# A change to a kernel

A Trainium2 kernel in raw Bass. Each change is traced through the code before it is run; then its result is given, and at the end why.

## The inputs

From the reference program:

~~~python
kernel_name = 'mk_seq_preln_d2_jaxref_r8_30d22e'
~~~

The reference program's inputs, by name, type and shape:

~~~text
L0_attn_x: float32 [8, 512, 128]
L0_attn_W_pe: float32 [8, 62]
L0_attn_b_pe: float32 [62]
L0_attn_stt_energy: float32 [1, 16, 1, 31]
L0_attn_W_fc: float32 [128, 128]
L0_attn_gamma: float32 [128]
L0_attn_beta: float32 [128]
L0_ffn_w_gate: float32 [352, 128]
L0_ffn_w_up: float32 [352, 128]
L0_ffn_w_down: float32 [128, 352]
L1_attn_qkv_w: float32 [128, 384]
L1_attn_qkv_b: float32 [384]
L1_attn_qn_scale: float32 [8]
L1_attn_qn_bias: float32 [8]
L1_attn_kn_scale: float32 [8]
L1_attn_kn_bias: float32 [8]
L1_attn_ttt_gate: float32 [128, 512]
L1_attn_ttt_val: float32 [128, 512]
L1_attn_ttt_proj: float32 [512, 128]
L1_attn_proj_w: float32 [128, 128]
L1_attn_proj_b: float32 [128]
L1_ffn_Wg: float32 [128, 8]
L1_ffn_bg: float32 [8]
L1_ffn_W1: float32 [8, 128, 512]
L1_ffn_b1: float32 [8, 512]
L1_ffn_W2: float32 [8, 512, 128]
L1_ffn_b2: float32 [8, 128]
~~~

## The kernel

This version passes the check below. Parts that the changes do not touch are left out, as marked.

~~~python
from contextlib import ExitStack
import numpy as np
import concourse.bass as bass
from concourse import mybir
F32 = mybir.dt.float32
I32 = mybir.dt.int32
BF16 = mybir.dt.bfloat16
U32 = mybir.dt.uint32
ALU = mybir.AluOpType
ACT = mybir.ActivationFunctionType
AX = mybir.AxisListType
P = 128
# ... lines 13 to 15 left out
        self.sem, self.unit, self.credit = sem, unit, credit
    def at(self, count):
        return count * self.unit + self.credit * self.unit
    def again(self, total):
        return Signal(self.sem, self.unit, self.credit + total)
def build(nc, L0_attn_x, L0_attn_W_pe, L0_attn_b_pe, L0_attn_stt_energy, L0_attn_W_fc, L0_attn_gamma,
# ... lines 22 to 25 left out
    NB, L, D = L0_attn_x.shape
    T = NB * L
    NT = T // P
    TPB = L // P
    K = L0_attn_stt_energy.shape[-1]
    H = L0_attn_stt_energy.shape[1]
    HD = D // H
# ... lines 33 to 38 left out
    with ExitStack() as ctx:
        def sb(name, *shape, dt=F32):
            return ctx.enter_context(nc.sbuf_tensor(name, list(shape), dt))
        def signal(name, unit=1, credit=0):
# ... lines 43 to 47 left out
        banks = ctx.enter_context(nc.psum_tensor("banks", [P, 8, 512], F32))
        bank = [banks[:, i, :] for i in range(8)]
        X = sb("X", P, NT, D)
        XN = sb("XN", P, NT, D)
        ident = sb("ident", P, P)
        ones = sb("ones", P, P)
# ... lines 54 to 163 left out
        band_turned = signal("band_turned")
        conv_mm = signal("conv_mm")
# ... lines 166 to 179 left out
        FI = L0_ffn_w_gate.shape[0]
        FC = -(-FI // P)
        FP = FC * P
# ... lines 183 to 185 left out
        hq = view(o4, 2, TPB, FP)
        o4 += 2 * TPB * FP
        hqT = view(o4, 2, FP)
        o4 += 2 * FP
        xq = view(o4, 2, L)
        xqT = view(o4 + 2 * L, 2, L)
        o4 += 4 * L
        silu = view(o4, 2, FI)
        o4 += 2 * FI
        WNc = sb("WNc", P, 3 * FC, P)
        q_tmp = view(o4, 6, QN)
# ... lines 197 to 202 stand in the diff
        wn_in = signal("wn_in", 16)
        wq_ready = signal("wq_ready")
        wqT_mm = signal("wqT_mm")
        wqT_ready = signal("wqT_ready")
        hq_zero = signal("hq_zero")
        xq_ready = signal("xq_ready", credit=2)
        xqT_mm = signal("xqT_mm", credit=2)
        xqT_ready = signal("xqT_ready", credit=2)
        gu_mm = signal("gu_mm", credit=5)
        silu_ready = signal("silu_ready")
        h_ready = signal("h_ready", credit=2)
# ... lines 214 to 220 left out
        h_level = prod_ready.again(NB * NG)
        gate_mm = averaged.again(NB)
        XT, GATE4, UP4, HT, DOWN = 0, 1, (2, 3), 4, 5
        SMALL = 2.0 ** 22
        hqT_mm = signal("hqT_mm", credit=5)
        hqT_ready = signal("hqT_ready", credit=2)
        down_tile = signal("down_tile", credit=2)
        x2_ready = signal("x2_ready", credit=2)
        HID = L1_attn_ttt_gate.shape[1]
        HC = HID // P
        NH2 = 2 * H
        QK = view(0, NT, 2 * D)
        NE = L1_ffn_W1.shape[0]
# ... lines 234 to 247 left out
        tiled4 = view(o5, 4, P)
        o5 += 4 * P
        affine = sb("affine", P, 4)
        wide_made = wq_ready.again(1)
        affine_mm = wqT_mm.again(1)
        affine_ready = wqT_ready.again(3)
# ... lines 254 to 257 left out
        b_qkv = sb("b_qkv", P, 3 * D + NE)
        w_router = w_qkv[:, 3 * D:]
        router_sums = band_turned.again(NB * NG)
        router_made = conv_mm.again(NB * NG)
# ... lines 262 to 265 left out
        q_scale, q_bias, k_scale, k_bias = (sb(n, P, HD) for n in ("q_scale", "q_bias", "k_scale", "k_bias"))
# ... lines 267 to 298 left out
        Wp_ = sb("ttt_proj_w", P, HC, D)
        WpT = sb("ttt_proj_wT", P, HID)
# ... lines 301 to 333 left out
        wpT_ready = signal("wpT_ready")
# ... lines 335 to 361 left out
        w_rt = sb("w_rt", P, NE)
# ... lines 363 to 368 left out
        before = sb("before", P, P)
# ... lines 370 to 442 left out
        PIECES = [(4 * q, min(4 * q + 4, CT)) for q in range(3)]
# ... lines 444 to 462 left out
        def layernorm_stats(src, n0, n1):
            for n in range(n0, n1):
                nc.vector.bn_stats(stats[:, n, :], src[:, n, :]).then_inc(ln["stats"].sem, ln["stats"].unit)
# ... lines 466 to 468 left out
        LOTS = [(0, 28), (0, 16), (28, 32), (16, 32), (0, 24), (24, 32)]
        GN_FIRST, LN_FIRST, GN_LAST, LN_LAST, LN3_FIRST, LN3_LAST = range(6)
        assert NT == 32 and NB == 8
        def layernorm_ve(dve, r, eps, n0=0, n1=NT):
# ... lines 473 to 477 left out
            v.tensor_tensor(t0, mean_e, mean_o, ALU.add).then_inc(ln["step"].sem, ln["step"].unit)
            dve.wait_ge(ln["step"].sem, ln["step"].at(base + 1))
            v.tensor_tensor(t1, mean_e, mean_o, ALU.subtract).then_inc(ln["step"].sem, ln["step"].unit)
            dve.wait_ge(ln["step"].sem, ln["step"].at(base + 2))
            v.tensor_tensor(t2, m2_e, m2_o, ALU.add).then_inc(ln["step"].sem, ln["step"].unit)
            dve.wait_ge(ln["step"].sem, ln["step"].at(base + 3))
            v.scalar_tensor_tensor(t3, t1, 0.25, t1, ALU.mult, ALU.mult).then_inc(ln["step"].sem, ln["step"].unit)
            dve.wait_ge(ln["step"].sem, ln["step"].at(base + 4))
            v.tensor_scalar(mu, t0, 0.5, None, ALU.mult).then_inc(ln["step"].sem, ln["step"].unit)
            dve.wait_ge(ln["step"].sem, ln["step"].at(base + 5))
            v.scalar_tensor_tensor(t1, t2, 1.0 / D, t3, ALU.mult, ALU.add).then_inc(ln["step"].sem, ln["step"].unit)
            dve.wait_ge(ln["step"].sem, ln["step"].at(base + 6))
            v.tensor_scalar(v_e, t1, eps, None, ALU.add).then_inc(ln["ve"].sem, ln["ve"].unit)
        def layernorm_inv(dve, r, n0=0, n1=NT):
# ... lines 492 to 495 left out
            v.reciprocal(t0, root).then_inc(ln["step"].sem, ln["step"].unit)
            dve.wait_ge(ln["step"].sem, ln["step"].at(base + 7))
            v.tensor_tensor(t1, t0, t0, ALU.mult).then_inc(ln["step"].sem, ln["step"].unit)
            dve.wait_ge(ln["step"].sem, ln["step"].at(base + 8))
            v.tensor_tensor(t2, t1, v_e, ALU.mult).then_inc(ln["step"].sem, ln["step"].unit)
            dve.wait_ge(ln["step"].sem, ln["step"].at(base + 9))
            v.tensor_scalar(t1, t2, -0.5, 1.5, ALU.mult, ALU.add).then_inc(ln["step"].sem, ln["step"].unit)
            dve.wait_ge(ln["step"].sem, ln["step"].at(base + 10))
            v.tensor_tensor(inv_, t1, t0, ALU.mult).then_inc(ln["step"].sem, ln["step"].unit)
            dve.wait_ge(ln["step"].sem, ln["step"].at(base + 11))
        def lot_ve(dve, lot, n_stats):
            n0, n1 = LOTS[lot]
# ... lines 508 to 514 left out
            v.tensor_tensor(t0, mean_e, mean_o, ALU.add).then_inc(ln["step"].sem, ln["step"].unit)
            v.tensor_tensor(t1, mean_e, mean_o, ALU.subtract).then_inc(ln["step"].sem, ln["step"].unit)
            v.tensor_tensor(t2, m2_e, m2_o, ALU.add).then_inc(ln["step"].sem, ln["step"].unit)
            dve.wait_ge(ln["step"].sem, ln["step"].at(base + 3))
            v.tensor_scalar(mu, t0, 0.5, None, ALU.mult).then_inc(ln["step"].sem, ln["step"].unit)
            v.scalar_tensor_tensor(t3, t1, 0.25, t1, ALU.mult, ALU.mult).then_inc(ln["step"].sem, ln["step"].unit)
            dve.wait_ge(ln["step"].sem, ln["step"].at(base + 5))
            v.scalar_tensor_tensor(t0, t2, 1.0 / D, t3, ALU.mult, ALU.add).then_inc(ln["step"].sem, ln["step"].unit)
            dve.wait_ge(ln["step"].sem, ln["step"].at(base + 6))
            v.tensor_scalar(v_e, t0, eps, None, ALU.add).then_inc(ln["ve"].sem, ln["ve"].unit)
        def lot_root(act, lot):
            n0, n1 = LOTS[lot]
            act.wait_ge(ln["ve"].sem, ln["ve"].at(3 + lot))
            nc.scalar.activation(std[:, n0:n1], ve[:, n0:n1], ACT.Sqrt).then_inc(ln["std"].sem, ln["std"].unit)
        def lot_rstd(dve, lot):
            n0, n1 = LOTS[lot]
# ... lines 531 to 538 left out
                v.reciprocal(t0, root).then_inc(ln["step"].sem, ln["step"].unit)
                dve.wait_ge(ln["step"].sem, ln["step"].at(base + 7))
            v.tensor_tensor(t1, t0, t0, ALU.mult).then_inc(ln["step"].sem, ln["step"].unit)
            dve.wait_ge(ln["step"].sem, ln["step"].at(base + 8))
            v.tensor_tensor(t2, t1, v_e, ALU.mult).then_inc(ln["step"].sem, ln["step"].unit)
            dve.wait_ge(ln["step"].sem, ln["step"].at(base + 9))
            v.tensor_scalar(t1, t2, -0.5, 1.5, ALU.mult, ALU.add).then_inc(ln["step"].sem, ln["step"].unit)
            dve.wait_ge(ln["step"].sem, ln["step"].at(base + 10))
            v.tensor_tensor(r, t1, t0, ALU.mult).then_inc(ln["step"].sem, ln["step"].unit)
            dve.wait_ge(ln["step"].sem, ln["step"].at(base + 11))
            v.scalar_tensor_tensor(sh, mu, -1.0, r, ALU.mult, ALU.mult).then_inc(shift_ready.sem, shift_ready.unit)
        def layernorm_shift(n0=0, n1=NT):
            nc.vector.scalar_tensor_tensor(shift[:, n0:n1], mean[:, n0:n1], -1.0, rstd[:, n0:n1], ALU.mult, ALU.mult).then_inc(shift_ready.sem, shift_ready.unit)
# ... lines 552 to 560 left out
        def layernorm_root(act, r, n0=0, n1=NT):
            act.wait_ge(ln["ve"].sem, ln["ve"].at(CHAIN_OF[r]))
            nc.scalar.activation(std[:, n0:n1], ve[:, n0:n1], ACT.Sqrt).then_inc(ln["std"].sem, ln["std"].unit)
        WQ = w_tmp[:, 0, :].rearrange("p (a b) -> p a b", b=P)
        def weight_levels(dve, part):
            src = WNc[:].rearrange("p a b -> p (a b)").rearrange("p (n k) -> p n k", k=16)
            nb = src.shape[1]
            am, sc, fl, iv, lo = (q_small[:, i, 0:nb] for i in range(5))
# ... lines 569 to 572 left out
            if part == 0:
                dve.wait_ge(consts_in.sem, consts_in.at(n_consts[0]))
                v.tensor_reduce(am, src, AX.X, ALU.max, apply_absolute_value=True).then_inc(fp4_step.sem, fp4_step.unit)
                dve.wait_ge(fp4_step.sem, fp4_step.at(1))
                v.tensor_scalar(sc, am, 1.0 / 6.0, 1e-12, ALU.mult, ALU.max).then_inc(fp4_step.sem, fp4_step.unit)
                dve.wait_ge(fp4_step.sem, fp4_step.at(2))
                v.reciprocal(iv, sc).then_inc(fp4_step.sem, fp4_step.unit)
                dve.wait_ge(fp4_step.sem, fp4_step.at(3))
                v.tensor_scalar(lo, iv, 1.0 - 2.0 ** -23, None, ALU.mult).then_inc(fp4_step.sem, fp4_step.unit)
# ... lines 582 to 603 left out
        class Rounding:
            def __init__(self, width, blocks, small, scaled, levels, steps, step, base, divided, binade, level, done, parts):
                self.width, self.nb, self.blocks = width, width // 16, blocks
                self.small, self.scaled, self.levels, self.steps = small, scaled, levels, steps
                self.step, self.base, self.divided, self.binade, self.level, self.done, self.parts = step, base, divided, binade, level, done, parts
            def factor(self, g, which):
                return self.small[:, 2 + 3 * which + g % 3, 0:TPB * self.nb]
            def by_blocks(self, v, c0=0, c1=TPB):
                return v.rearrange("p (c n k) -> p c n k", c=TPB, k=16)[:, c0:c1]
            def by_factor(self, g, which, c0=0, c1=TPB):
                return self.factor(g, which).rearrange("p (c n) -> p c n", c=TPB)[:, c0:c1].unsqueeze(3).to_broadcast([P, c1 - c0, self.nb, 16])
            def part(self, v, hf):
                c = TPB // self.parts
                return v.rearrange("p (c x) -> p c x", c=TPB)[:, c * hf:c * hf + c]
            def value(self, g):
                return self.scaled[g % 2]
            def level_of(self, g):
                return self.levels[g % 2]
        XR4 = Rounding(D, x_blocks, x_small, [q_tmp[:, 0, i * L:(i + 1) * L] for i in range(2)], [q_tmp[:, 5, i * L:(i + 1) * L] for i in range(2)],
                       bank[XT].rearrange("p (c x) -> p c x", c=TPB), fp4_step, 9, x_divided, x_binade, x_level, xq_ready, 1)
        HR4 = Rounding(FI, h_blocks, q_small, [q_tmp[:, 1 + i, :] for i in range(2)], [q_tmp[:, 3 + i, :] for i in range(2)],
                       banks[:, 6:8, 0:FI], h_step, 0, h_divided, h_binade, h_level, hq_ready, 2)
        assert TPB == 4
        def block_maxima(dve, w, g):
            am = w.small[:, 0, 0:TPB * w.nb]
            if w is XR4:
                dve.wait_ge(ln["out"].sem, ln["out"].at(NT + (g + 1) * TPB))
            else:
                dve.wait_ge(h_ready.sem, h_ready.at((g + 1) * TPB))
            nc.vector.tensor_reduce(am.rearrange("p (c n) -> p c n", c=TPB), w.blocks(g), AX.X, ALU.max, apply_absolute_value=True).then_inc(w.step.sem, w.step.unit)
        def block_factors(dve, w, g):
            v, base = nc.vector, w.base + 4 * g
            am, iv = (w.small[:, i, 0:TPB * w.nb] for i in range(2))
# ... lines 637 to 654 stand in the diff
            upper = w.value(g).bitcast(BF16).rearrange("p (c x u) -> p c x u", c=TPB, u=2)[:, c * hf:c * hf + c, :, 1]
            nc.scalar.activation(w.steps, upper, ACT.Abs, scale=SMALL).then_inc(w.binade.sem, w.binade.unit)
        def level_add(dve, w, g, hf):
            dve.wait_ge(w.binade.sem, w.binade.at(w.parts * g + hf + 1))
            x = w.part(w.value(g), hf)
            nc.vector.scalar_tensor_tensor(x, w.steps, 1.5, x, ALU.max, ALU.add).then_inc(w.level.sem, w.level.unit)
        def level_less(dve, w, g, hf):
            dve.wait_ge(w.level.sem, w.level.at(2 * (w.parts * g + hf) + 1))
# ... lines 663 to 668 stand in the diff
                pool.wait_ge(xqT_mm.sem, xqT_mm.at(g - 1))
            pool.tensor_tensor(out=in_blocks(xq[:, g % 2, :].rearrange("p (c d) -> p c d", c=TPB), TPB), in0=XR4.by_blocks(XR4.level_of(g)),
                               in1=XR4.by_factor(g, 1), op=ALU.mult).then_inc(xq_ready.sem, xq_ready.unit)
        def h_back(pool, g, hf):
            c0, c1 = 2 * hf, 2 * hf + 2
            pool.wait_ge(h_level.sem, h_level.at(4 * g + 2 * hf + 2))
            if g >= 2:
                pool.wait_ge(hqT_mm.sem, hqT_mm.at((g - 1) * TPB))
            pool.tensor_tensor(out=in_blocks(hq[:, g % 2, c0:c1, 0:FI], 2), in0=HR4.by_blocks(HR4.level_of(g), c0, c1),
                               in1=HR4.by_factor(g, 1, c0, c1), op=ALU.mult).then_inc(hq_ready.sem, hq_ready.unit)
# ... lines 679 to 684 left out
        XB = X[:].rearrange("p (b c) d -> p b (c d)", b=NB)
        XNB = XN[:].rearrange("p (b c) d -> p b (c d)", b=NB)
        @block.sync
        def _(sp):
# ... lines 689 to 818 left out
            for q, (c0, c1) in enumerate(PIECES):
                for k, dst in ((0, bn_l), (1, b2_l)):
                    rows = buf_dram[k * REGION:k * REGION + CAP, :]
                    whole = min(c1, CT - 1)
                    sp.dma_start(dst[:, 0, c0:whole, :], rows[c0 * P:whole * P, :].rearrange("(c p) d -> p c d", p=P)).then_inc(piece_in[q].sem, piece_in[q].unit)
                    if c1 == CT:
# ... lines 825 to 834 left out
        def _(pool):
            pool.iota(inv_count[:], [[1, L]], base=1, channel_multiplier=0, allow_small_or_imprecise_dtypes=True).then_inc(made.sem, made.unit)
            pool.memset(head_rows[:], 0.0).then_inc(zeroed.sem, zeroed.unit)
            pool.memset(ident[:], 0.0).then_inc(made.sem, made.unit)
            pool.memset(own_head[:], 1.0).then_inc(made.sem, made.unit)
            pool.memset(ones[:], 1.0).then_inc(made.sem, made.unit)
# ... lines 841 to 843 left out
            pool.affine_select(out=ident[:], in_=ident[:], compare_op=ALU.not_equal, fill=1.0, base=0,
                                        pattern=[[-1, P]], channel_multiplier=1).then_inc(made2.sem, made2.unit)
            pool.affine_select(out=own_head[:], in_=own_head[:], compare_op=ALU.is_ge, fill=0.0, base=0,
                                        pattern=[[-HD, H]], channel_multiplier=1).then_inc(made2.sem, made2.unit)
            pool.wait_ge(made2.sem, made2.at(2))
            pool.affine_select(out=own_head[:], in_=own_head[:], compare_op=ALU.is_ge, fill=0.0, base=HD - 1,
                                        pattern=[[HD, H]], channel_multiplier=-1).then_inc(made2.sem, made2.unit)
            for q in range(8):
# ... lines 852 to 857 stand in the diff
            for half, w in enumerate((w_dyn, w_gate)):
                pool.tensor_tensor(
                    out=w[:].rearrange("p g (j k) -> p g j k", j=HG)[:, :, :, 0:K],
                    in0=w_pe[:, half * K:(half + 1) * K].unsqueeze(1).unsqueeze(1).to_broadcast([P, NG, HG, K]),
                    in1=own_head[:].rearrange("p (j g) -> p g j", j=HG).unsqueeze(3).to_broadcast([P, NG, HG, K]),
                    op=ALU.mult).then_inc(made2.sem, made2.unit)
# ... lines 864 to 899 left out
            def x_beta(b):
# ... lines 901 to 905 left out
                pool.tensor_tensor(out=X[:, b * TPB:(b + 1) * TPB, :], in0=X[:, b * TPB:(b + 1) * TPB, :],
                                   in1=beta[:].unsqueeze(1).to_broadcast([P, TPB, D]), op=ALU.add).then_inc(xbeta_ready.sem, xbeta_ready.unit)
            def less_maximum(b, g):
# ... lines 909 to 913 left out
                pool.tensor_tensor(out=e, in0=e, in1=emax[:, g, :].unsqueeze(2).to_broadcast([P, NBL, K]), op=ALU.subtract).then_inc(e_sub.sem, e_sub.unit)
            def normal_weights(b, g):
# ... lines 916 to 923 left out
                pool.tensor_tensor(out=padded[:, g, :].rearrange("p (i w) -> p i w", w=WIN)[:, :, FIRST_TAP:FIRST_TAP + K],
                                   in0=e_rows[:, g, :, 0:K], in1=einv[:, g, :].unsqueeze(2).to_broadcast([P, NBL, K]), op=ALU.mult).then_inc(w_ready.sem, w_ready.unit)
# ... lines 926 to 942 left out
            def times_gamma(b):
                pool.wait_ge(centred.sem, centred.at((b + 1) * TPB))
                pool.tensor_tensor(out=XN[:, b * TPB:(b + 1) * TPB, :], in0=XN[:, b * TPB:(b + 1) * TPB, :],
                                   in1=gamma[:].unsqueeze(1).to_broadcast([P, TPB, D]), op=ALU.mult).then_inc(gamma_applied.sem, gamma_applied.unit)
# ... lines 947 to 950 left out
            pool.memset(hq[:, :, :, FI:], 0.0).then_inc(hq_zero.sem, hq_zero.unit)
            round_divide(pool, XR4, 0)
            times_gamma(NB - 1)
            round_divide(pool, XR4, 1)
            x_back(pool, 0)
            x_back(pool, 1)
# ... lines 957 to 972 stand in the diff
                    pool.wait_ge(unit_ready.sem, unit_ready.at(g - 1))
                pool.wait_ge(qk_squared.sem, qk_squared.at(g + 1))
                pool.tensor_tensor(out=sq[:, :, 0:4], in0=sq[:, :, 0:4], in1=sq[:, :, 4:8], op=ALU.add).then_inc(sum_step.sem, sum_step.unit)
                pool.wait_ge(sum_step.sem, sum_step.at(2 * g + 1))
                pool.tensor_tensor(out=sq[:, :, 0:2], in0=sq[:, :, 0:2], in1=sq[:, :, 2:4], op=ALU.add).then_inc(sum_step.sem, sum_step.unit)
                pool.wait_ge(sum_step.sem, sum_step.at(2 * g + 2))
                pool.tensor_tensor(out=sum_sq[:, g * TPB * NH2:(g + 1) * TPB * NH2].unsqueeze(2),
# ... lines 980 to 986 left out
            with pool.Fori(0, NB) as g:
                pool.tensor_tensor(out=X[:, bass.ds(g * TPB, TPB), :], in0=X[:, bass.ds(g * TPB, TPB), :],
                                               in1=b_proj[:].unsqueeze(1).to_broadcast([P, TPB, D]), op=ALU.add).then_inc(xb_ready.sem, xb_ready.unit)
# ... lines 990 to 993 left out
            pool.tensor_scalar(eI[:], ident[:], NS_E, None, ALU.mult)
            pool.tensor_scalar(kI[:], ident[:], NS_K, None, ALU.mult).then_inc(ns["ident"].sem, ns["ident"].unit)
# ... lines 996 to 999 left out
            pool.tensor_tensor(out=router_x[:], in0=VN[:, :, D:], in1=std[:].unsqueeze(2).to_broadcast([P, NT, NE]), op=ALU.mult).then_inc(rt["lx"].sem, rt["lx"].unit)
            pool.wait_ge(rt["lx"].sem, rt["lx"].at(2))
            pool.wait_ge(folded.sem, folded.at(3))
            pool.tensor_tensor(out=router_x[:], in0=router_x[:], in1=router_b[:].unsqueeze(1).to_broadcast([P, NT, NE]), op=ALU.add).then_inc(rt["lx"].sem, rt["lx"].unit)
            pool.wait_ge(ns["upd"].sem, ns["upd"].at(3 * STEPS))
            pool.iota(XR[:, :, D], [[L, NB], [1, TPB]], base=0, channel_multiplier=TPB, allow_small_or_imprecise_dtypes=True).then_inc(ns["ident"].sem, ns["ident"].unit)
            pool.wait_ge(ns["ident"].sem, ns["ident"].at(2))
# ... lines 1007 to 1036 left out
        def _(act):
# ... lines 1038 to 1042 left out
            def normalised(b):
# ... lines 1044 to 1047 left out
                for n in range(b * TPB, (b + 1) * TPB):
                    nc.scalar.activation(XN[:, n, :], X[:, n, :], ACT.Identity, bias=shift[:, n:n + 1], scale=rstd[:, n:n + 1]).then_inc(ln["out"].sem, ln["out"].unit)
# ... lines 1050 to 1091 left out
            def conv_turned(b):
# ... lines 1093 to 1097 left out
                nc.scalar.activation(cvT.rearrange("d (j p) -> d p j", j=TPB), bank[ACC[b % 2]][:].rearrange("d (p j) -> d p j", j=TPB), ACT.Copy).then_inc(cvT_ready.sem, cvT_ready.unit)
# ... lines 1099 to 1103 left out
            for b in range(-1, NB):
# ... lines 1105 to 1108 left out
                if b == -1:
                    by_group = cvT[:, 0:P].rearrange("o (g j d) -> o j g d", j=HG, g=NG)
                    act.wait_ge(wfc_in.sem, wfc_in.at(1))
                    nc.scalar.activation(by_group, w_fc[:].rearrange("o (j g d) -> o j g d", j=HG, g=NG), ACT.Copy).then_inc(wfc_grouped.sem, wfc_grouped.unit)
# ... lines 1113 to 1133 left out
            def normalised2(b):
                act.wait_ge(shift_ready.sem, shift_ready.at(3 + (LN_FIRST if b < 4 else LN_LAST)))
                for n in range(b * TPB, (b + 1) * TPB):
                    nc.scalar.activation(XN[:, n, :], X[:, n, :], ACT.Identity, bias=shift[:, n:n + 1], scale=rstd[:, n:n + 1]).then_inc(ln["out"].sem, ln["out"].unit)
            def codes_turned(g):
# ... lines 1139 to 1141 left out
                nc.scalar.activation(xqT[:, g % 2, :], bank[XT][:], ACT.Identity).then_inc(xqT_ready.sem, xqT_ready.unit)
# ... lines 1143 to 1145 left out
            nc.scalar.activation(wguT[:, 0, :], bank[WQB[0]][:, 0:FP], ACT.Copy).then_inc(wqT_ready.sem, wqT_ready.unit)
            nc.scalar.activation(wguT[:, 1, :], bank[WQB[1]][:, 0:FP], ACT.Copy).then_inc(wqT_ready.sem, wqT_ready.unit)
            nc.scalar.activation(wdT[:].rearrange("p a b -> p (a b)"), bank[WQB[2]][:, 0:FP], ACT.Copy).then_inc(wqT_ready.sem, wqT_ready.unit)
            for b in range(4, NB - 1):
                group_normalised(b, GN_FIRST)
            lot_root(act, LN_FIRST)
            lot_root(act, GN_LAST)
            normalised2(0)
            normalised2(1)
            group_normalised(NB - 1, GN_LAST)
            round_binade(act, XR4, 0, 0)
            normalised2(2)
# ... lines 1158 to 1163 stand in the diff
                if n >= 2:
                    act.wait_ge(h_ready.sem, h_ready.at(n - 1))
                nc.scalar.activation(silu[:, j % 2, :], bank[GATE4][:, 0:FI], ACT.Silu).then_inc(silu_ready.sem, silu_ready.unit)
            def hidden_turned(g, j):
                n = g * TPB + j
# ... lines 1169 to 1175 stand in the diff
            for i in range(NB + 2):
# ... lines 1177 to 1203 stand in the diff
                    act.wait_ge(xT5_mm.sem, xT5_mm.at(g - 1))
                for j in range(TPB):
                    n = g * TPB + j
                    nc.scalar.activation(xs5[:, g % 2, j * P:(j + 1) * P], X[:, n, :], ACT.Identity,
                                         bias=shift[:, n:n + 1], scale=rstd[:, n:n + 1]).then_inc(ln["out"].sem, ln["out"].unit)
            def xT5_copy(g):
                act.wait_ge(xT5_mm.sem, xT5_mm.at(g + 1))
                if g >= 2:
                    act.wait_ge(qkv_mm.sem, qkv_mm.at((g - 1) * TPB))
                nc.scalar.activation(xT5[:, g % 2, :], bank[0][:], ACT.Copy).then_inc(xT5_ready.sem, xT5_ready.unit)
# ... lines 1214 to 1230 left out
            def turned_back(g):
                act.wait_ge(kB_mm.sem, kB_mm.at(g + 1))
                act.wait_ge(k_saved[g % 2].sem, k_saved[g % 2].at(g // 2))
                nc.scalar.activation(kBs[:, g % 2, :], bank[1][:], ACT.Copy).then_inc(kB_ready.sem, kB_ready.unit)
# ... lines 1235 to 1237 left out
            act.wait_ge(affine_ready.sem, affine_ready.at(1))
# ... lines 1239 to 1250 left out
            def proj_turned(r):
                act.wait_ge(ns["pT_mm"].sem, ns["pT_mm"].at(r))
                nc.scalar.activation(Wp_[:].rearrange("p c d -> p (c d)"), bank[7][:], ACT.Copy).then_inc(ns["pT"].sem, ns["pT"].unit)
            for r in range(STEPS):
# ... lines 1255 to 1259 left out
                def tile_(n, c):
# ... lines 1261 to 1263 left out
                    nc.scalar.activation(hT[:, q, :], bank[2][:], ACT.Copy).then_inc(tt["hT"].sem, tt["hT"].unit)
# ... lines 1265 to 1268 left out
                    nc.scalar.activation(t_dpT[:, q, :], bank[3][:, P:2 * P], ACT.Copy).then_inc(tt["dpT"].sem, tt["dpT"].unit)
# ... lines 1270 to 1281 left out
                if r == 0:
                    act.wait_ge(fold_mm.sem, fold_mm.at(1))
                    nc.scalar.activation(b1_T[:], bank[7][:, 3 * P:3 * P + NE * FCH], ACT.Copy).then_inc(ex["b1"].sem, ex["b1"].unit)
                    nc.scalar.activation(junk[:, 0:2 * P], bank[7][:, 0:2 * P], ACT.Copy).then_inc(folded.sem, folded.unit)
                    act.wait_ge(fold_mm.sem, fold_mm.at(2))
                    nc.scalar.activation(w_proj[:, D:], bank[7][:, 2 * P:2 * P + NE], ACT.Copy).then_inc(folded.sem, folded.unit)
                    nc.scalar.activation(router_b[:], bank[7][:, 2 * P + NE:2 * P + 2 * NE], ACT.Copy).then_inc(folded.sem, folded.unit)
                for it in range(NS_ITERS):
                    z = 3 * ((NS_ITERS - 1) * r + it)
                    if it:
                        for m in range(3):
                            act.wait_ge(ns["M_mm"].sem, ns["M_mm"].at(z - 3 + m + 1))
                            nc.scalar.activation(nsM[:, m, :], bank[m][:, 0:P], ACT.Copy).then_inc(ns["M"].sem, ns["M"].unit)
# ... lines 1295 to 1342 left out
        def _(pe):
# ... lines 1344 to 1389 left out
            nc.tensor.transpose(bank[FCB][:, 0:NG + 2], head_rows[:], ident[0:NG + 2, 0:NG + 2]).then_inc(cols_mm.sem, cols_mm.unit)
# ... lines 1391 to 1394 left out
            for b in range(-1, NB):
# ... lines 1396 to 1404 left out
                if b == 0:
                    pe.wait_ge(wfc_grouped.sem, wfc_grouped.at(1))
                    pe.wait_ge(cols_ready.sem, cols_ready.at(1))
                    nc.tensor.transpose(bank[FCB][:, 0:P], cvT[:, 0:P], ident[:]).then_inc(wfcT_mm.sem, wfcT_mm.unit)
# ... lines 1409 to 1417 left out
            for i, t in enumerate(WQB):
                for c in range(FC):
                    m = nc.tensor.transpose(bank[t][:, c * P:(c + 1) * P], WQ[:, i * FC + c, :], ident[:])
# ... lines 1421 to 1424 left out
            def x_transposes(g):
                pe.wait_ge(xq_ready.sem, xq_ready.at(g + 1))
                pe.wait_ge(xqT_ready.sem, xqT_ready.at(g))
                pe.wait_ge(x_level.sem, x_level.at(2 * min(g + 2, NB)))
                for j in range(TPB):
                    m = nc.tensor.transpose(bank[XT][:, j * P:(j + 1) * P], xq[:, g % 2, j * P:(j + 1) * P], ident[:])
                m.then_inc(xqT_mm.sem, xqT_mm.unit)
            def gate_up(g, j):
                n = g * TPB + j
                if j == 0:
                    pe.wait_ge(xqT_ready.sem, xqT_ready.at(g + 1))
                pe.wait_ge(silu_ready.sem, silu_ready.at(n))
                lhs = xqT[:, g % 2, j * P:(j + 1) * P]
                nc.tensor.matmul(bank[GATE4][:, 0:FI], lhs, wguT[:, 0, 0:FI], start=True, stop=True).then_inc(gate_mm.sem, gate_mm.unit)
                pe.wait_ge(h_ready.sem, h_ready.at(n + 1 - 2))
                nc.tensor.matmul(bank[UP4[j % 2]][:, 0:FI], lhs, wguT[:, 1, 0:FI], start=True, stop=True).then_inc(gu_mm.sem, gu_mm.unit)
            def h_transposes(g, j):
# ... lines 1442 to 1450 stand in the diff
                if j == 0:
                    pe.wait_ge(x2_ready.sem, x2_ready.at(g))
                pe.wait_ge(hqT_ready.sem, hqT_ready.at(n + 1))
                for c in range(FC):
                    m = nc.tensor.matmul(bank[DOWN][:, j * P:(j + 1) * P], hqT[:, j % 2, c * P:(c + 1) * P], wdT[:, c, :],
                                         start=c == 0, stop=False)
# ... lines 1457 to 1480 stand in the diff
                        gate_up(i, j)
                    if i >= 2:
                        down(i - 2, j)
            pe.wait_ge(x2_ready.sem, x2_ready.at(NB))
            pe.wait_ge(wpT_ready.sem, wpT_ready.at(1))
            pe.wait_ge(affine_ready.sem, affine_ready.at(1))
            pe.wait_ge(router_made.sem, router_made.at(2))
            def xT5_transposes(g):
# ... lines 1489 to 1491 left out
                for j in range(TPB):
                    m = nc.tensor.transpose(bank[0][:, j * P:(j + 1) * P], xs5[:, g % 2, j * P:(j + 1) * P], ident[:])
                m.then_inc(xT5_mm.sem, xT5_mm.unit)
            def turn_kq(g):
                pe.wait_ge(unit_ready.sem, unit_ready.at(g + 1))
                for part, (at_, to, done) in enumerate(((D, 6, kT_ready), (0, 7, qT_ready))):
                    if g:
                        pe.wait_ge(done.sem, done.at(g))
                    for j in range(TPB):
                        m = nc.tensor.transpose(bank[to][:, j * P:(j + 1) * P], QK[:, g * TPB + j, at_:at_ + D], ident[:])
                    m.then_inc(kqT_mm.sem, kqT_mm.unit)
            def turn_k_back(g):
# ... lines 1504 to 1506 left out
                for j in range(TPB):
                    m = nc.tensor.transpose(bank[1][:, j * P:(j + 1) * P], kTs[:, g % 2, j * P:(j + 1) * P], ident[:])
# ... lines 1509 to 1528 left out
            for r in range(STEPS):
# ... lines 1530 to 1539 left out
                def grad_gate(n, c):
                    s, j = slot(c)
                    pe.wait_ge(tt["da"].sem, tt["da"].at(r * NT + n + 1))
                    mm(bank[6][:], k_l[:, s, j, :], t_da[:, c % 2, :], start=c == 0, stop=n is NT - 1).then_inc(tt["gG"].sem, tt["gG"].unit)
                def grad_val(n, c):
                    s, j = slot(c)
                    pe.wait_ge(tt["db"].sem, tt["db"].at(r * NT + n + 1))
                    mm(bank[7][:], k_l[:, s, j, :], t_db[:, c % 2, :], start=c == 0, stop=n is NT - 1).then_inc(tt["gV"].sem, tt["gV"].unit)
                def grad_proj(n, c):
                    mm(bank[5][:], t_dp[:, c % 2, :], t_h[:, c % 2, :], start=c == 0, stop=n is NT - 1).then_inc(tt["gP"].sem, tt["gP"].unit)
                def tile_(n, c):
# ... lines 1551 to 1574 left out
                    nc.tensor.transpose(bank[3][:, P:2 * P], t_dp[:, q, :], ident[:]).then_inc(tt["dpT_mm"].sem, tt["dpT_mm"].unit)
# ... lines 1576 to 1579 left out
                    mm(bank[4][:], t_dpT[:, q, :], WpT[:]).then_inc(tt["dh"].sem, tt["dh"].unit)
# ... lines 1581 to 1762 left out
        def _(dve):
# ... lines 1764 to 1786 left out
            def row_maximum(b, g):
# ... lines 1788 to 1791 left out
                nc.vector.tensor_reduce(emax[:, g, :], e_rows[:, g, :, 0:K], AX.X, ALU.max).then_inc(e_max.sem, e_max.unit)
            def weight_sums(b, g):
# ... lines 1794 to 1797 left out
                nc.vector.tensor_reduce(esum[:, g, :], e_rows[:, g, :, 0:K], AX.X, ALU.add).then_inc(e_sum.sem, e_sum.unit)
# ... lines 1799 to 1864 left out
            def first_sum(b):
# ... lines 1866 to 1869 left out
                for n in range(b * TPB, (b + 1) * TPB):
                    nc.vector.bn_stats(stats[:, n, :], X[:, n, :]).then_inc(ln["stats"].sem, ln["stats"].unit)
# ... lines 1872 to 1881 left out
            def make_h(g, j):
# ... lines 1883 to 1885 left out
                nc.vector.tensor_tensor(HB[:, n, :], silu[:, j % 2, :], bank[UP4[j % 2]][:, 0:FI], ALU.mult).then_inc(h_ready.sem, h_ready.unit)
            block_maxima(dve, XR4, 0)
            block_factors(dve, XR4, 0)
            first_sum(5)
            block_maxima(dve, XR4, 1)
            block_factors(dve, XR4, 1)
            def levelled(w, g, hf):
                level_add(dve, w, g, hf)
                level_less(dve, w, g, hf)
            levelled(XR4, 0, 0)
            first_sum(6)
# ... lines 1897 to 1931 stand in the diff
            lot_rstd(dve, LN3_LAST)
            def bias_qkv(g):
                for j in range(TPB):
                    n = g * TPB + j
                    dve.wait_ge(qkv_mm.sem, qkv_mm.at(n + 1))
                    nc.vector.tensor_tensor(QK[:, n, :], bank[2 + j][:, 0:2 * D], b_qkv[:, 0:2 * D], ALU.add).then_inc(qk_biased.sem, qk_biased.unit)
                    nc.vector.tensor_tensor(VN[:, n, :], bank[2 + j][:, 2 * D:3 * D + NE], b_qkv[:, 2 * D:3 * D + NE], ALU.add).then_inc(v_biased.sem, v_biased.unit)
            def unit(g):
# ... lines 1940 to 1955 left out
                v = QK[:, g * TPB:(g + 1) * TPB, :].rearrange("p c (h d) -> p c h d", d=HD)
                nc.vector.tensor_tensor(v, v, heads.rearrange("p (a b) -> p a b", a=TPB).unsqueeze(3).to_broadcast([P, TPB, NH2, HD]), ALU.mult).then_inc(unit_ready.sem, unit_ready.unit)
            dve.wait_ge(router_made.sem, router_made.at(2))
# ... lines 1959 to 1966 left out
            for r in range(STEPS):
# ... lines 1968 to 1977 left out
                def tile_(n, c):
# ... lines 1979 to 1995 left out
                    TT(t_dp[:, q:q + 1, :], bank[3][:, 0:P].unsqueeze(1), VN[:, bass.ds(n, 1), 0:D], ALU.subtract).then_inc(tt["dp"].sem, tt["dp"].unit)
# ... lines 1997 to 2023 left out
                if r == 0:
                    dve.wait_ge(ns["ident"].sem, ns["ident"].at(1))
# ... lines 2026 to 2226 left out
            def merge_piece(q):
                c0, c1 = PIECES[q]
# ... lines 2229 to 2277 left out
~~~

## The check

Each version is built for the chip and then run in the instruction-level simulator with its race detector on. The run must end, and the outputs must be finite and agree with the reference within bounds. A version can fail by a data race, a semaphore race, a deadlock, NaN or inf, wrong values, a read of memory that it has not written, or a refusal by the build. The simulator fills memory that was never written with NaN and refuses most reads of bytes that still belong to an earlier tile. The race detector takes semaphore waits and drains, with what follows from them, as order. Queue order serves between TensorE's matmuls and transposes, except in the row-tile case below; on another engine it does not order a compute instruction's write after an earlier compute instruction's read, whatever the distance. It also counts as data races, when nothing orders them, two engines on one PSUM bank and 32-partition quadrant, reads included; two matmuls from different row tiles of one tiling mode into one bank and quadrant; and two Pool instructions in which different Q7 cores both read or both write the same 16 partitions, the cores being counted from each operand's start partition. A wait on an engine's compute instruction covers its earlier compute instructions. Most reads of SBUF or PSUM bytes last written under another tensor's name are refused, padding included.

## Change 1, to the kernel above

~~~diff
--- before.py
+++ after.py
@@ -197,6 +197,7 @@
         assert o4 + 6 * QN <= 30000
         q_small = sb("q_small", P, 8, QN // 16)
         x_small = sb("x_small", P, 8, L // 16)
+        least_scale = sb("least_scale", P, 1)
         wguT = sb("wguT", P, 2, FP)
         wdT = sb("wdT", P, FC, D)
         zeroed = signal("zeroed")
@@ -637,18 +638,25 @@
             if g >= 3:
                 dve.wait_ge(w.done.sem, w.done.at(w.parts * (g - 2)))
             dve.wait_ge(w.step.sem, w.step.at(base + 1))
-            v.tensor_scalar(w.factor(g, 1), am, -SMALL / 6.0, -SMALL * 1e-12, ALU.mult, ALU.min).then_inc(w.step.sem, w.step.unit)
+            n = TPB * w.nb
+            v.scalar_tensor_tensor(w.factor(g, 1), am, -SMALL / 6.0, least_scale[:, 0:1].to_broadcast([P, n]), ALU.mult, ALU.min).then_inc(w.step.sem, w.step.unit)
             dve.wait_ge(w.step.sem, w.step.at(base + 2))
             v.reciprocal(iv, w.factor(g, 1)).then_inc(w.step.sem, w.step.unit)
             dve.wait_ge(w.step.sem, w.step.at(base + 3))
-            v.tensor_scalar(w.factor(g, 0), iv, -(1.0 - 2.0 ** -23), None, ALU.mult).then_inc(w.step.sem, w.step.unit)
-        def round_divide(pool, w, g):
+            v.scalar_tensor_tensor(w.factor(g, 0), iv, -(1.0 - 2.0 ** -23), ones[:, 0:1].to_broadcast([P, n]), ALU.mult, ALU.mult).then_inc(w.step.sem, w.step.unit)
+        def round_divide(pool, w, g, hf=0):
+            c = TPB // w.parts
+            c0, c1 = c * hf, c * hf + c
             pool.wait_ge(w.step.sem, w.step.at(w.base + 4 * (g + 1)))
             if g >= 2:
                 pool.wait_ge(w.level.sem, w.level.at(2 * w.parts * (g - 1)))
-            pool.tensor_tensor(out=w.by_blocks(w.value(g)), in0=w.blocks(g), in1=w.by_factor(g, 0), op=ALU.mult).then_inc(w.divided.sem, w.divided.unit)
+            pool.tensor_tensor(out=w.by_blocks(w.value(g), c0, c1), in0=w.blocks(g)[:, c0:c1], in1=w.by_factor(g, 0, c0, c1), op=ALU.mult).then_inc(w.divided.sem, w.divided.unit)
         def round_binade(act, w, g, hf):
-            act.wait_ge(w.divided.sem, w.divided.at(g + 1))
+            act.wait_ge(w.divided.sem, w.divided.at(w.parts * g + hf + 1))
+            if w is XR4 and g >= 2:
+                act.wait_ge(xqT_ready.sem, xqT_ready.at(g - 1))
+            if w is HR4 and not g:
+                act.wait_ge(affine_ready.sem, affine_ready.at(1))
             if g or hf:
                 act.wait_ge(w.level.sem, w.level.at(2 * (w.parts * g + hf)))
             c = TPB // w.parts
@@ -663,6 +671,8 @@
             if g >= 2:
                 dve.wait_ge(w.done.sem, w.done.at(w.parts * (g - 1)))
             nc.vector.scalar_tensor_tensor(w.part(w.level_of(g), hf), w.steps, 1.5, w.part(w.value(g), hf), ALU.max, ALU.subtract).then_inc(w.level.sem, w.level.unit)
+        def h_bank(g, j):
+            return UP4[0] if g >= NB - 2 and j % 2 else HT
         def x_back(pool, g):
             pool.wait_ge(x_level.sem, x_level.at(2 * g + 2))
             if g >= 2:
@@ -852,6 +862,7 @@
                 pool.memset(ci_diag.rearrange("p s g i j d -> p (s g i j d)")[:, q * L:(q + 1) * L], 0.0).then_inc(conv_zero.sem, conv_zero.unit)
             for q in range(8):
                 pool.memset(padded.rearrange("p g w -> p (g w)")[:, q * L:(q + 1) * L], 0.0).then_inc(conv_zero.sem, conv_zero.unit)
+            pool.memset(least_scale[:], -(2.0 ** 22) * 1e-12)
             pool.memset(minus_half[:], -0.5).then_inc(rt_made.sem, rt_made.unit)
             pool.wait_ge(made2.sem, made2.at(3))
             pool.wait_ge(first_in.sem, first_in.at(N_FIRST))
@@ -957,16 +968,19 @@
             n0, n1 = LOTS[LN_LAST]
             pool.wait_ge(ln["ve"].sem, ln["ve"].at(3 + LN_LAST))
             pool.tensor_tensor(out=std[:, n0:n1], in0=ve[:, n0:n1], in1=minus_half[:, 0:1].to_broadcast([P, n1 - n0]), op=ALU.pow).then_inc(ln["std"].sem, ln["std"].unit)
+            round_divide(pool, XR4, 2)
             for i in range(NB + 1):
                 if i:
-                    round_divide(pool, HR4, i - 1)
+                    round_divide(pool, HR4, i - 1, 0)
+                    round_divide(pool, HR4, i - 1, 1)
                 if i + 2 < NB:
-                    round_divide(pool, XR4, i + 2)
+                    x_back(pool, i + 2)
                 if i:
                     h_back(pool, i - 1, 0)
+                if i + 3 < NB:
+                    round_divide(pool, XR4, i + 3)
+                if i:
                     h_back(pool, i - 1, 1)
-                if i + 2 < NB:
-                    x_back(pool, i + 2)
             for g in range(NB):
                 sq = SQ[:, g * TPB:(g + 1) * TPB, :].rearrange("p c (h d) -> p (c h) d", d=HD)
                 if 2 <= g < NB - 1:
@@ -1158,6 +1172,7 @@
             round_binade(act, XR4, 1, 0)
             normalised2(3)
             codes_turned(0)
+            round_binade(act, XR4, 2, 0)
             def gated_linear(g, j):
                 n = g * TPB + j
                 act.wait_ge(gate_mm.sem, gate_mm.at(n + 1))
@@ -1169,7 +1184,7 @@
                 act.wait_ge(hqT_mm.sem, hqT_mm.at(n + 1))
                 if n >= 2:
                     act.wait_ge(down_tile.sem, down_tile.at(n - 1))
-                nc.scalar.activation(hqT[:, j % 2, :], bank[HT][:, 0:FP], ACT.Copy).then_inc(hqT_ready.sem, hqT_ready.unit)
+                nc.scalar.activation(hqT[:, j % 2, :], bank[h_bank(g, j)][:, 0:FP], ACT.Copy).then_inc(hqT_ready.sem, hqT_ready.unit)
             def summed_down(g):
                 act.wait_ge(down_tile.sem, down_tile.at((g + 1) * TPB))
                 nc.scalar.activation(XB[:, g, :], bank[DOWN][:], ACT.Copy).then_inc(x2_ready.sem, x2_ready.unit)
@@ -1177,27 +1192,27 @@
                 for j in range(TPB):
                     if i >= 2:
                         hidden_turned(i - 2, j)
-                    if j == 2 and 1 <= i <= NB:
-                        round_binade(act, HR4, i - 1, 1)
                     if j == 3 and i + 1 < NB:
                         codes_turned(i + 1)
                     if i < NB:
                         gated_linear(i, j)
-                    if j == 0 and 1 <= i <= NB:
-                        round_binade(act, HR4, i - 1, 0)
-                    if j == 1 and i + 2 < NB:
-                        round_binade(act, XR4, i + 2, 0)
-                    if i == NB + 1 and j == 0:
+                    if j in (1, 2) and 1 <= i <= NB:
+                        round_binade(act, HR4, i - 1, j - 1)
+                    if j == 3 and i + 3 < NB:
+                        round_binade(act, XR4, i + 3, 0)
+                    if i == 1 and j == 0:
                         act.wait_ge(wpT_mm.sem, wpT_mm.at(1))
-                        nc.scalar.activation(WpT[:], bank[XT][:], ACT.Copy).then_inc(wpT_ready.sem, wpT_ready.unit)
+                        nc.scalar.activation(WpT[:], bank[DOWN][:], ACT.Copy).then_inc(wpT_ready.sem, wpT_ready.unit)
                         act.wait_ge(affine_mm.sem, affine_mm.at(1))
                         nc.scalar.activation(affine[:].unsqueeze(2), bank[7][:].rearrange("p (a b) -> p a b", a=4)[:, :, 0:1], ACT.Copy).then_inc(affine_ready.sem, affine_ready.unit)
+                    if i == NB + 1 and j == 0:
                         nc.scalar.activation(std[:, 0:1], ones[:, 0:1], ACT.Sqrt)
                 for b in ((4, 5), (6,), (7,))[i] if i < 3 else ():
                     normalised2(b)
+                if i == NB + 1:
+                    lot_root(act, LN3_FIRST)
                 if i >= 2:
                     summed_down(i - 2)
-            lot_root(act, LN3_FIRST)
             def normalised5(g):
                 act.wait_ge(shift_ready.sem, shift_ready.at(3 + (LN3_FIRST if g < LOTS[LN3_FIRST][1] // TPB else LN3_LAST)))
                 if g >= 2:
@@ -1442,9 +1457,12 @@
                 n = g * TPB + j
                 if j % 2 == 0:
                     pe.wait_ge(hq_ready.sem, hq_ready.at(2 * g + j // 2 + 1))
-                pe.wait_ge(hqT_ready.sem, hqT_ready.at(n))
+                early = g >= NB - 2
+                if early:
+                    pe.wait_ge(h_ready.sem, h_ready.at(NT))
+                pe.wait_ge(hqT_ready.sem, hqT_ready.at(n - 1 if early else n))
                 for c in range(FC):
-                    m = nc.tensor.transpose(bank[HT][:, c * P:(c + 1) * P], hq[:, g % 2, j, c * P:(c + 1) * P], ident[:])
+                    m = nc.tensor.transpose(bank[h_bank(g, j)][:, c * P:(c + 1) * P], hq[:, g % 2, j, c * P:(c + 1) * P], ident[:])
                 m.then_inc(hqT_mm.sem, hqT_mm.unit)
             def down(g, j):
                 n = g * TPB + j
@@ -1457,24 +1475,23 @@
                 m = nc.tensor.matmul(bank[DOWN][:, j * P:(j + 1) * P], ident[:], X[:, n, :], start=False, stop=True)
                 m.then_inc(down_tile.sem, down_tile.unit)
             def later_weights():
-                pe.wait_ge(xqT_ready.sem, xqT_ready.at(NB))
                 for c in range(HC):
-                    m = nc.tensor.transpose(bank[XT][:, c * P:(c + 1) * P], Wp_[:, c, :], ident[:])
+                    m = nc.tensor.transpose(bank[DOWN][:, c * P:(c + 1) * P], Wp_[:, c, :], ident[:])
                 m.then_inc(wpT_mm.sem, wpT_mm.unit)
-                nc.tensor.matmul(bank[GATE4][:, 0:NE], ones[:], w_rt[:], start=True, stop=True).then_inc(router_sums.sem, router_sums.unit)
-                pe.wait_ge(h_level.sem, h_level.at(4 * NB))
+                nc.tensor.matmul(bank[HT][:, 0:NE], ones[:], w_rt[:], start=True, stop=True).then_inc(router_sums.sem, router_sums.unit)
                 pe.wait_ge(wide_made.sem, wide_made.at(4))
                 for i in range(4):
                     m = nc.tensor.transpose(bank[7][:, i * P:(i + 1) * P], tiled4[:, i, :], ident[:])
                 m.then_inc(affine_mm.sem, affine_mm.unit)
             x_transposes(0)
             for i in range(NB + 2):
-                if i == NB + 1:
-                    pe.wait_ge(h_ready.sem, h_ready.at(NT))
+                if i == 1:
                     later_weights()
                 for j in range(TPB):
-                    if i >= 2:
+                    if 2 <= i < NB or i >= NB and j == 0:
                         h_transposes(i - 2, j)
+                    if i >= NB and j < TPB - 1:
+                        h_transposes(i - 2, j + 1)
                     if j == 3 and i + 1 < NB:
                         x_transposes(i + 1)
                     if i < NB:
@@ -1897,35 +1914,41 @@
             levelled(XR4, 1, 0)
             first_sum(7)
             lot_ve(dve, LN_LAST, 3 * NT)
+            block_maxima(dve, XR4, 2)
+            block_factors(dve, XR4, 2)
+            for j, v in enumerate((k_scale, k_bias, q_scale, q_bias)):
+                nc.vector.tensor_copy(tiled4[:, j, :].rearrange("p (h d) -> p h d", d=HD), v[:].unsqueeze(1).to_broadcast([P, H, HD])).then_inc(wide_made.sem, wide_made.unit)
+            nc.vector.memset(b_qkv[:, 3 * D:], 0.0).then_inc(router_made.sem, router_made.unit)
             for i in range(NB):
                 make_h(i, 0)
                 if i + 2 < NB:
-                    block_maxima(dve, XR4, i + 2)
-                    block_factors(dve, XR4, i + 2)
+                    levelled(XR4, i + 2, 0)
                 make_h(i, 1)
                 if i:
                     levelled(HR4, i - 1, 0)
                 else:
                     lot_rstd(dve, LN_LAST)
-                if i + 2 < NB:
-                    levelled(XR4, i + 2, 0)
+                if i == 1:
+                    dve.wait_ge(router_sums.sem, router_sums.at(1))
+                    nc.vector.scalar_tensor_tensor(w_router, bank[HT][:, 0:NE], -1.0 / D, w_rt[:], ALU.mult, ALU.add).then_inc(router_made.sem, router_made.unit)
                 make_h(i, 2)
+                if i + 3 < NB:
+                    block_maxima(dve, XR4, i + 3)
+                    block_factors(dve, XR4, i + 3)
                 if i:
                     levelled(HR4, i - 1, 1)
                 make_h(i, 3)
                 block_maxima(dve, HR4, i)
                 block_factors(dve, HR4, i)
-            for j, v in enumerate((k_scale, k_bias, q_scale, q_bias)):
-                nc.vector.tensor_copy(tiled4[:, j, :].rearrange("p (h d) -> p h d", d=HD), v[:].unsqueeze(1).to_broadcast([P, H, HD])).then_inc(wide_made.sem, wide_made.unit)
+            n0, n1 = LOTS[LN3_FIRST]
+            dve.wait_ge(x2_ready.sem, x2_ready.at(2))
+            layernorm_stats(X, n0, n0 + 2 * TPB)
             levelled(HR4, NB - 1, 0)
             levelled(HR4, NB - 1, 1)
             dve.wait_ge(x2_ready.sem, x2_ready.at(NB - 2))
-            layernorm_stats(X, *LOTS[LN3_FIRST])
+            layernorm_stats(X, n0 + 2 * TPB, n1)
             lot_ve(dve, LN3_FIRST, 3 * NT + LOTS[LN3_FIRST][1])
             lot_rstd(dve, LN3_FIRST)
-            nc.vector.memset(b_qkv[:, 3 * D:], 0.0).then_inc(router_made.sem, router_made.unit)
-            dve.wait_ge(router_sums.sem, router_sums.at(1))
-            nc.vector.scalar_tensor_tensor(w_router, bank[GATE4][:, 0:NE], -1.0 / D, w_rt[:], ALU.mult, ALU.add).then_inc(router_made.sem, router_made.unit)
             dve.wait_ge(x2_ready.sem, x2_ready.at(NB))
             layernorm_stats(X, *LOTS[LN3_LAST])
             lot_ve(dve, LN3_LAST, 4 * NT)
~~~

### Trace

1. The diff in order.
- New SBUF `least_scale`.
- `block_factors`: two `tensor_scalar` become `scalar_tensor_tensor` with broadcast inputs.
- `round_divide` is split by `hf`, and `divided` now counts `parts` per group. `round_binade` waits on that count, on `xqT_ready` and on `affine_ready`.
- `h_bank`: odd tiles of the last two groups use bank 2.
- Pool gains a memset of `least_scale` and a new loop order.
- ACT: the XR4 binade is one group earlier, and the WpT/affine copies move to i=1 and read bank 5 (`DOWN`) and bank 7.
- PE: `h_transposes` runs early for g>=6. `later_weights` moves to i=1 and writes banks 5, 4 (`HT`) and 7.
- DVE: `tiled4`, the `b_qkv` memset and the router subtraction move early, and the subtraction reads bank 4. Statistics are split.

2. Is `least_scale` written before it is read? Pool's memset has no increment, but `memset(minus_half)...then_inc(rt_made...)` and every later Pool increment follow it. The first reader is `block_factors(dve, XR4, 0)`, after `ln["out"]` at NT+4, which ACT reaches after the group-norm stage that uses Pool's products. The value equals `-SMALL * 1e-12`, and `ones` is also an early Pool memset. Both are [P,1] broadcasts in SBUF starting at partition 0, legal for VectorE. The results match the old formulas: min against the same constant, and a multiply by 1.

3. Do the counts of `divided` agree? HR4 has parts=2, so group g yields 2g+1 and 2g+2, and the wait is `w.parts * g + hf + 1`. XR4 has parts=1: g+1. The step counts stay at four per group: a reduce, two factors, a reciprocal. The overwrite of `scaled[g%2]` waits on level 2*parts*(g-1), which is all of group g-2. These close.

4. Does the XR4 binade, which writes bank 0, collide with the transposes there? `x_transposes(1)` waits on `x_level` 2*3=6, which needs group 2; binade 2 follows `codes_turned(0)`. At i=0, binade 3 follows `codes_turned(1)`, and `x_transposes(2)` needs level 8, group 3. In the last use, binade 7 at i=4 follows `codes_turned(5)`, and `x_transposes(6)` needs 2*8. Ordered on both sides.

5. Bank 5 at i=1: PE transposes `Wp_` there and ACT copies it out after `gated_linear(1, 0)`. The next writer is `down(0, 0)`, which waits on `hqT_ready.at(1)`, made by ACT's `hidden_turned(0, 0)` at i=2, behind the copy. Earlier ACT readers are covered by `xqT_ready.at(1)`. Earlier DVE readers are covered by `h_ready.at(2)`, which PE waits for at n=3. Closed.

6. Bank 7 at i=1: PE writes the affine transposes and ACT copies them out at j=0. The HR4 binade of group 0 writes banks 6:8 at j=1, behind `affine_ready.at(1)`. DVE reads the steps only after that binade. Closed.

7. Bank 4 at i=1: PE issues `nc.tensor.matmul(bank[HT][:, 0:NE], ones[:], w_rt[:]...)`. DVE waits on `router_sums.at(1)`, so the read follows the write. The question is the next writer: what keeps `h_transposes(0, 0)`, at i=2 j=0, behind the DVE read of `bank[HT][:, 0:NE]`?

8. DVE order in i=1: `make_h(1, 0)` (n=4), `levelled(XR4, 3, 0)`, `make_h(1, 1)` (n=5, h_ready 6), `levelled(HR4, 0, 0)` (h_level 2), the router read, `make_h(1, 2)` (h_ready 7), `block_maxima(XR4, 4)`, `levelled(HR4, 0, 1)`, `make_h(1, 3)`.

9. PE waits up to `h_transposes(0, 0)`:
- The last gate_up before it is n=7: `silu_ready.at(7)` and `h_ready.at(n + 1 - 2)` = at(6). Six is `make_h(1, 1)`, one place before the read.
- `x_transposes(2)`, at i=1 j=3, waits on `xq_ready.at(3)`, `xqT_ready.at(2)` and `x_level.at(8)`. The last of these is `levelled(XR4, 3, 0)`, before the read.
- `h_transposes(0, 0)` itself waits on `hq_ready.at(1)` and, since early is false, `hqT_ready.at(0)`, which needs no new increment.

10. Could a longer chain close it? `hq_ready.at(1)` is Pool's `h_back(0, 0)`, which waits on `h_level.at(2)`, also before the read. Pool work ahead of it in i=1 is two HR4 divides (group 0 factors from i=0) and `x_back(3)` (x_level 8 and xqT_mm 2). Pool's `round_divide(XR4, 4)`, whose factors DVE makes after the read, stands behind `h_back(0, 0)`. `silu_ready.at(7)` is ACT's gated_linear n=6, which waits on `h_ready.at(5)`; ahead of it stands binade HR4 (0,0), which waits on nothing DVE issues after the read. No chain reaches the read or anything after it.

11. So the DVE read of bank 4, columns 0:NE on all partitions, and PE's transpose into columns 0:P of bank 4 have no order. The Trainium skill's PSUM page says two engines on one bank and quadrant at once collide, reads included. The old code read the sums from `GATE4` after all gates were done.

12. Remaining places, briefly. In the early transposes, banks 4 and 2 alternate; `hqT_ready.at(n - 1)` covers the copy of tile n-2 in the same bank, and `h_ready.at(NT)` frees bank 2. For g=6 j=0, PE's earlier `hqT_ready.at(24)` from `down(5, 3)` covers bank 4. Split statistics total the same 28 and follow `x2_ready.at(2)` and at(6). DMA waits for `Wp_` and `w_rt`, and the placement of `tiled4` inside its view region, are in omitted lines and are not judged. Reused semaphores (`conv_mm`, `band_turned`, `wq_ready`) receive new increments only after the conv and weight stages whose results DVE and PE already consumed.

13. Ranking: the bank 4 pair in step 11 is missing an order on every schedule, since no wait joins it, and it arises at i=2. Nothing printed fails before it. The forecast is a data race between the router subtraction on DVE and `h_transposes(0, 0)` on TensorE.

Verdict before the run: it fails with a data race (chance of passing: 12 in 100).

### Result

The version failed with a data race.

~~~text
PsumBankConflict: PSUM bank conflict (core 0): PE WRITE(banks) and the earlier DVE READ(banks) both use PSUM bank 4, partitions 0-31, and nothing orders them: the earlier instruction is DVE instruction #420 and engine PE is only synchronized with DVE instructions through #419.
Prior Instruction I-8166 : DVE TensorScalarPtr wait:S[band_turned]>=33 out=[dt.float32@w_qkv_set+384:[[392, 128], [1, 8]]] in=[dt.float32@banks_set+2048:[[4096, 128], [1, 8]], -0.0078125, dt.float32@w_rt_set:[[8, 128], [1, 8]]] op0=AluOpType.mult reverse0=False op1=AluOpType.add reverse1=False apply_transpose=False is_tensor_scalar_addr=False is_scalar_tensor_tensor=True is_tensor_tensor_scan=False negate_second_output=False  update:S[conv_mm]++1
Current Instruction I-4514 :  PE Matmult wait:S[hqT_ready]>=2 out=[dt.float32@banks_set+2048:[[4096, 128], [1, 128]]] in=[dt.float32@ident_set:[[128, 128], [1, 128]], dt.float32@arena_set+11264:[[30000, 128], [1, 128]]] start_tensor_calc=True stop_tensor_calc=True is_transpose=True tile_size=(128, 128) tile_position=(0, 0) 
~~~

## Trying a fix

Steps 7 to 11 found this. DVE #420 is the router subtraction, waiting on `band_turned` and incrementing `conv_mm`, which `router_made` reuses. The PE transpose at `hqT_ready` >= 2 is `h_transposes(0, 0)`. PE reaches only #419. It must wait on the subtraction's own increment.

~~~diff
--- before.py
+++ after.py
@@ -1488,4 +1488,6 @@
                 if i == 1:
                     later_weights()
+                if i == 2:
+                    pe.wait_ge(router_made.sem, router_made.at(2))
                 for j in range(TPB):
                     if 2 <= i < NB or i >= NB and j == 0:
~~~

The memset gives `router_made` its first count and the subtraction its second, so `at(2)` puts the bank 4 read before every hidden transpose. No deadlock follows: the subtraction needs only PE work from i=1 or earlier. The later identical wait stays valid. The remaining risk is a fault hidden behind i=2, likely in left-out view placements or reused semaphores; the printed early transposes of the last two groups close. Chance of passing: 80 in 100.

The patched version passed the check.

The run confirms that the wait at `i == 2` orders the bank 4 read before `h_transposes(0, 0)` and that no second fault hid behind it; the patched version was not run on a chip. The patch cures the fault and gives up only the freedom of that transpose, and of TensorE's work behind it, to start ahead of the read. "It must wait on the subtraction's own increment" is too narrow: `h_ready.at(7)`, from `make_h(1, 2)` behind the read, covers it too. The forecast's risk in left-out lines was a guess.

## Why change 1 failed

The check decides it, and the Trainium skill's PSUM page agrees: two engines on one bank and quadrant must be ordered, reads included. Before the change the sums lay in `bank[GATE4]`, and PE's `pe.wait_ge(router_made.sem, router_made.at(2))` stood before its later work. On a chip an overlap raises `PSUM_COLLISION` and spoils reads, and a late DVE read would take transposed codes as router sums.

The trace in hindsight. The forecast was right. Steps 7 to 10 decided it by following the PE waits that step 9 lists back to DVE work ahead of the read.

Two statements are false. Step 9: "`make_h(1, 1)`, one place before the read"; `levelled(HR4, 0, 0)`, two DVE instructions, stands between them, as step 8 lists. Step 12: "Split statistics total the same 28"; `LOTS[LN3_FIRST]` is (0, 24), so the split is 8 + 16 = 24. Neither touches the finding.

The pass of the patched version settles, for the checker, the doubts over banks 0, 2, 5 and 7, `least_scale`, and the omitted lines for `Wp_`, `w_rt` and `tiled4` that step 12 left unjudged.

To carry over. When a one-off matmul result moves into a PSUM bank that a loop will reuse, trace the waits on TensorE up to and including the bank's next writer back to the reader's queue and check that at least one of them, directly or through other engines, reaches the read itself or a compute instruction or drain behind it, since a wait on the instruction just ahead of the read does not cover it.
